# Reordered expert-tile pipeline: step order on the tensor, vector and scalar queues, hidden-transpose lag raised from two to three, first two scatter-add tiles peeled

A Trainium2 kernel in raw Bass, reviewed for correctness before it was run.

## The reference

~~~python
import numpy as np
import jax
import jax.numpy as jnp
def _softmax(x, axis=-1):
    return jax.nn.softmax(x, axis=axis)
def _gelu(x):
    return jax.nn.gelu(x, approximate=True)
def _silu(x):
    return jax.nn.silu(x)
def _sigmoid(x):
    return jax.nn.sigmoid(x)
def _layernorm(x, axis=-1, eps=1e-05):
    m = jnp.mean(x, axis=axis, keepdims=True)
    v = jnp.var(x, axis=axis, keepdims=True)
    return (x - m) / jnp.sqrt(v + eps)
def _scatter_add(tgt, idx, src, axis=0):
    return tgt.at[idx].add(src)
def _segment_sum(src, seg, n):
    return jax.ops.segment_sum(src, seg, n)
kernel_name = 'mk_xattn_ffn_d1_seqx_r8_581a45'
def setup_inputs(seed: int=0):
    np.random.seed(seed)
    _w = jnp.asarray
    def _rec_inputs():
        import jax
        import jax.numpy as jnp
        _rk = jax.random.key(seed)
        x = -0.000125 + 0.9999 * jax.random.normal(jax.random.fold_in(_rk, 1), (16, 128, 256), jnp.float32)
        _lenS = 128 - jax.random.randint(jax.random.fold_in(_rk, 7), (16,), 0, max(1, 128 // 4) + 1, jnp.int32)
        _lenS2 = 128 - jax.random.randint(jax.random.fold_in(_rk, 8), (16,), 0, max(1, 128 // 4) + 1, jnp.int32)
        _ctx_2048P = jax.random.normal(jax.random.fold_in(_rk, 11), (16, 16, 256), jnp.float32)
        _ctx_2048c = jax.random.dirichlet(jax.random.fold_in(_rk, 511), 0.3 * jnp.ones((16,), jnp.float32), (16, 128))
        _ctx_2048t = jnp.einsum('bsk,bkd->bsd', _ctx_2048c, _ctx_2048P)
        _ctx_2048t = _ctx_2048t * jax.lax.rsqrt(jnp.mean(jnp.square(_ctx_2048t)) + 1e-12) * 0.953939
        ctx_2048 = -1.52775e-05 + 0.999936 * (_ctx_2048t + 0.3 * jax.random.normal(jax.random.fold_in(_rk, 611), (16, 128, 256), jnp.float32))
        return (x, ctx_2048)
    x, ctx_2048 = _rec_inputs()
    def _L0_xattn_setup():
        import jax, jax.numpy as jnp
        import numpy as np
        B, DIM1, DIM2, LATENT, T = (16, 128, 128, 64, 256)
        LN_EPS = 1e-05
        key = jax.random.key(seed)
        ks = jax.random.split(key, 8)
        def xavier(k, shape):
            fan_out, fan_in = shape
            std = float(np.sqrt(2.0 / (fan_in + fan_out)))
            return jax.random.normal(k, shape, dtype=jnp.float32) * std
        return {'input1': jax.random.normal(ks[0], (B, DIM1, T), dtype=jnp.float32), 'input2': jax.random.normal(ks[1], (B, DIM2, T), dtype=jnp.float32), 'theta_w': xavier(ks[2], (LATENT, DIM2)), 'theta_b': jnp.zeros((LATENT,), jnp.float32), 'phi_w': xavier(ks[3], (LATENT, DIM1)), 'phi_b': jnp.zeros((LATENT,), jnp.float32), 'g_w': xavier(ks[4], (LATENT, DIM1)), 'g_b': jnp.zeros((LATENT,), jnp.float32), 'ln_gamma': jnp.ones((LATENT, T), jnp.float32), 'ln_beta': jnp.zeros((LATENT, T), jnp.float32), 'out_w': xavier(ks[5], (DIM2, LATENT)), 'out_b': jnp.zeros((DIM2,), jnp.float32)}
    _L0_xattn_all = _L0_xattn_setup()
    _L0_xattn_in = {k: v for k, v in _L0_xattn_all.items() if k in ('theta_w', 'theta_b', 'phi_w', 'phi_b', 'g_w', 'g_b', 'ln_gamma', 'ln_beta', 'out_w', 'out_b')}
    del _L0_xattn_all
    def _L0_ffn_setup():
        import jax, jax.numpy as jnp
        import numpy as np
        DIM = 256
        INTER = 176
        E = 16
        TOPK = 4
        G = 4
        TOPK_G = 2
        N_SHARED = 2
        SHARED_INTER = N_SHARED * INTER
        ROUTE_SCALE = 1.0
        def _moe_forward(x, Wg, W1, W3, W2, Ws1, Ws3, Ws2):
            B, S, D = x.shape
            xt = x.reshape(-1, D)
            T = xt.shape[0]
            scores = jax.nn.softmax(xt @ Wg.T, axis=-1)
            sg = scores.reshape(T, G, E // G)
            group_scores = sg.max(axis=-1)
            gidx = jax.lax.top_k(group_scores, TOPK_G)[1]
            gmask = jax.nn.one_hot(gidx, G, dtype=jnp.float32).sum(axis=1) > 0
            masked = jnp.where(gmask[:, :, None], sg, -jnp.inf).reshape(T, E)
            topi = jax.lax.top_k(masked, TOPK)[1]
            weights = jnp.take_along_axis(scores, topi, axis=1) * ROUTE_SCALE
            combine = jnp.zeros((T, E), xt.dtype).at[jnp.arange(T)[:, None], topi].add(weights)
            h = jax.nn.silu(jnp.einsum('td,eid->eti', xt, W1)) * jnp.einsum('td,eid->eti', xt, W3)
            expert_out = jnp.einsum('eti,edi->etd', h, W2)
            y = jnp.einsum('etd,te->td', expert_out, combine)
            z = jax.nn.silu(xt @ Ws1.T) * (xt @ Ws3.T) @ Ws2.T
            return (y + z).reshape(B, S, D)
        key = jax.random.key(seed)
        ks = jax.random.split(key, 8)
        s = 0.02
        x = jax.random.normal(ks[0], (1, 256, DIM), dtype=jnp.float32)
        Wg = jax.random.normal(ks[1], (E, DIM), dtype=jnp.float32) * s
        W1 = jax.random.normal(ks[2], (E, INTER, DIM), dtype=jnp.float32) * s
        W3 = jax.random.normal(ks[3], (E, INTER, DIM), dtype=jnp.float32) * s
        W2 = jax.random.normal(ks[4], (E, DIM, INTER), dtype=jnp.float32) * s
        Ws1 = jax.random.normal(ks[5], (SHARED_INTER, DIM), dtype=jnp.float32) * s
        Ws3 = jax.random.normal(ks[6], (SHARED_INTER, DIM), dtype=jnp.float32) * s
        Ws2 = jax.random.normal(ks[7], (DIM, SHARED_INTER), dtype=jnp.float32) * s
        return {'x': x, 'Wg': Wg, 'W1': W1, 'W3': W3, 'W2': W2, 'Ws1': Ws1, 'Ws3': Ws3, 'Ws2': Ws2}
    _L0_ffn_all = _L0_ffn_setup()
    _L0_ffn_in = {k: v for k, v in _L0_ffn_all.items() if k in ('Wg', 'W1', 'W3', 'W2', 'Ws1', 'Ws3', 'Ws2')}
    del _L0_ffn_all
    return {'x': x, 'ctx_2048': ctx_2048, 'L0_xattn_theta_w': _L0_xattn_in['theta_w'], 'L0_xattn_theta_b': _L0_xattn_in['theta_b'], 'L0_xattn_phi_w': _L0_xattn_in['phi_w'], 'L0_xattn_phi_b': _L0_xattn_in['phi_b'], 'L0_xattn_g_w': _L0_xattn_in['g_w'], 'L0_xattn_g_b': _L0_xattn_in['g_b'], 'L0_xattn_ln_gamma': _L0_xattn_in['ln_gamma'], 'L0_xattn_ln_beta': _L0_xattn_in['ln_beta'], 'L0_xattn_out_w': _L0_xattn_in['out_w'], 'L0_xattn_out_b': _L0_xattn_in['out_b'], 'L0_ffn_Wg': _L0_ffn_in['Wg'], 'L0_ffn_W1': _L0_ffn_in['W1'], 'L0_ffn_W3': _L0_ffn_in['W3'], 'L0_ffn_W2': _L0_ffn_in['W2'], 'L0_ffn_Ws1': _L0_ffn_in['Ws1'], 'L0_ffn_Ws3': _L0_ffn_in['Ws3'], 'L0_ffn_Ws2': _L0_ffn_in['Ws2']}
def reference(x, ctx_2048, L0_xattn_theta_w, L0_xattn_theta_b, L0_xattn_phi_w, L0_xattn_phi_b, L0_xattn_g_w, L0_xattn_g_b, L0_xattn_ln_gamma, L0_xattn_ln_beta, L0_xattn_out_w, L0_xattn_out_b, L0_ffn_Wg, L0_ffn_W1, L0_ffn_W3, L0_ffn_W2, L0_ffn_Ws1, L0_ffn_Ws3, L0_ffn_Ws2):
    import jax
    import jax.numpy as jnp
    def _L0_xattn_ref(input1, input2, theta_w, theta_b, phi_w, phi_b, g_w, g_b, ln_gamma, ln_beta, out_w, out_b):
        import jax, jax.numpy as jnp
        import numpy as np
        B, DIM1, DIM2, LATENT, T = (16, 128, 128, 64, 256)
        LN_EPS = 1e-05
        theta_x = jnp.einsum('ld,bdt->btl', theta_w, input2) + theta_b
        phi_x = jnp.einsum('ld,bdt->blt', phi_w, input1) + phi_b[:, None]
        scores = jnp.einsum('btl,bls->bts', theta_x, phi_x)
        p = jax.nn.softmax(scores, axis=-1)
        g_x = jnp.einsum('ld,bdt->btl', g_w, input1) + g_b
        t_x = jnp.einsum('bts,bsl->blt', p, g_x)
        mu = jnp.mean(t_x, axis=(1, 2), keepdims=True)
        var = jnp.var(t_x, axis=(1, 2), keepdims=True)
        h = (t_x - mu) * jax.lax.rsqrt(var + LN_EPS) * ln_gamma + ln_beta
        h = jax.nn.relu(h)
        w_t = jnp.einsum('ol,blt->bot', out_w, h) + out_b[None, :, None]
        return w_t + input2
    def _L0_ffn_ref(x, Wg, W1, W3, W2, Ws1, Ws3, Ws2):
        import jax, jax.numpy as jnp
        import numpy as np
        DIM = 256
        INTER = 176
        E = 16
        TOPK = 4
        G = 4
        TOPK_G = 2
        N_SHARED = 2
        SHARED_INTER = N_SHARED * INTER
        ROUTE_SCALE = 1.0
        def _moe_forward(x, Wg, W1, W3, W2, Ws1, Ws3, Ws2):
            B, S, D = x.shape
            xt = x.reshape(-1, D)
            T = xt.shape[0]
            scores = jax.nn.softmax(xt @ Wg.T, axis=-1)
            sg = scores.reshape(T, G, E // G)
            group_scores = sg.max(axis=-1)
            gidx = jax.lax.top_k(group_scores, TOPK_G)[1]
            gmask = jax.nn.one_hot(gidx, G, dtype=jnp.float32).sum(axis=1) > 0
            masked = jnp.where(gmask[:, :, None], sg, -jnp.inf).reshape(T, E)
            topi = jax.lax.top_k(masked, TOPK)[1]
            weights = jnp.take_along_axis(scores, topi, axis=1) * ROUTE_SCALE
            combine = jnp.zeros((T, E), xt.dtype).at[jnp.arange(T)[:, None], topi].add(weights)
            h = jax.nn.silu(jnp.einsum('td,eid->eti', xt, W1)) * jnp.einsum('td,eid->eti', xt, W3)
            expert_out = jnp.einsum('eti,edi->etd', h, W2)
            y = jnp.einsum('etd,te->td', expert_out, combine)
            z = jax.nn.silu(xt @ Ws1.T) * (xt @ Ws3.T) @ Ws2.T
            return (y + z).reshape(B, S, D)
        return _moe_forward(x, Wg, W1, W3, W2, Ws1, Ws3, Ws2)
    x = x + _L0_xattn_ref(_layernorm(x, axis=-1), ctx_2048, L0_xattn_theta_w, L0_xattn_theta_b, L0_xattn_phi_w, L0_xattn_phi_b, L0_xattn_g_w, L0_xattn_g_b, L0_xattn_ln_gamma, L0_xattn_ln_beta, L0_xattn_out_w, L0_xattn_out_b)
    x = x + _L0_ffn_ref(_layernorm(x, axis=-1), L0_ffn_Wg, L0_ffn_W1, L0_ffn_W3, L0_ffn_W2, L0_ffn_Ws1, L0_ffn_Ws3, L0_ffn_Ws2)
    return x
_drawn_inputs = setup_inputs
def setup_inputs(seed=0):
    import zlib
    import numpy as np
    out = dict(_drawn_inputs(seed))
    spreads = {'L0_xattn_theta_b': (0.0, 0.1),
     'L0_xattn_phi_b': (0.0, 2.0),
     'L0_xattn_g_b': (0.0, 0.1),
     'L0_xattn_ln_gamma': (1.0, 0.2),
     'L0_xattn_ln_beta': (0.0, 0.1),
     'L0_xattn_out_b': (0.0, 0.534)}
    factors = {'L0_ffn_Wg': 8.0,
     'L0_ffn_W1': 8.0,
     'L0_ffn_W3': 8.0,
     'L0_ffn_W2': 8.0,
     'L0_ffn_Ws1': 4.418,
     'L0_ffn_Ws3': 4.368,
     'L0_ffn_Ws2': 4.372}
    for name, (base, spread) in spreads.items():
        noise = np.random.default_rng([zlib.crc32(name.encode()), seed]).standard_normal(out[name].shape)
        drawn = base * np.exp(spread * noise) if base else spread * noise
        out[name] = jnp.asarray(drawn.astype(out[name].dtype))
    for name, factor in factors.items():
        out[name] = (out[name] * factor).astype(out[name].dtype)
    return out
~~~

## The kernel before

This version passed the check below.

Parts that the change does not touch are left out, as marked.

~~~python
from contextlib import ExitStack
import numpy as np
import concourse.bass as bass
from concourse import mybir
ALU = mybir.AluOpType
ACT = mybir.ActivationFunctionType
AX = mybir.AxisListType
F32 = mybir.dt.float32
F16 = mybir.dt.float16
I32 = mybir.dt.int32
U32 = mybir.dt.uint32
P = 128
B = 16
T = 256
L = 64
NE = 16
NU = NE + 2
NF = 176
FC = NF // 2
NG = 4
TOPG = 2
TOPK = 4
EPS = 1e-5
WS = 64.0
REGION = B * P + P
NT = (B * P * TOPK + NE * (P - 1)) // P + 1
NT += -NT % 4
SLOTS = NE * REGION
UP1 = 2 * NF
W13 = 2 * 2 * UP1
W2 = 2 * 2 * T
WU = W13 + W2
ROW32 = T + NE + 1
ROW = 2 * ROW32
TOKENS = B * P
COLS = {}
_at = 0
for _n, _w in (("ident", P), ("mean", P), ("lower", NG * NG), ("rank", TOPK * NE), ("carry", 4 * NE),
               ("base", NE), ("token", B), ("pad", 1), ("tau", NT), ("half", NE), ("gamma", 2 * L), ("beta", 2 * L), ("gb", 2 * L),
               ("thw", L), ("phw", L), ("gw", L), ("wg", 2 * NE), ("outw", P), ("outb", 1), ("thb", 1), ("phb", 1)):
    COLS[_n] = (_at, _at + _w)
    _at += _w
NCOLS = _at
def build(nc, x, ctx_in, params, halves, w13_in, w2_in, out):
    scatter_rows = nc.dram_tensor("slot_rows", (SLOTS + P, ROW32), F32, kind="Internal").ap()
    sums = [nc.dram_tensor(f"sums{j}", (TOKENS + P, T), F32, kind="Internal").ap() for j in range(2)]
    with ExitStack() as stack:
        def sb(name, shape, dt=F32):
            return stack.enter_context(nc.sbuf_tensor(name, shape, dt))
        def sem(name):
            return stack.enter_context(nc.semaphore(name))
# ... lines 52 to 56 left out
        def own_wait(eng):
            eng.nop(nofuse=True)
        par = sb("par", [P, NCOLS])
        hal = sb("hal", [P, 3 * P], F16)
# ... lines 61 to 65 left out
        ctx_all = sb("ctx_all", [P, B * T])
        rows32 = sb("rows_all", [P, B * ROW32])
        rows_all = rows32[:, :].bitcast(F16)
        xT_all = sb("xT_all", [P, B * 4 * P], F16)
        w = sb("w", [P, NU * WU], F16)
        wst13 = sb("wst13", [P, 2, 2 * UP1])
        wst2 = sb("wst2", [FC, 2, 2 * T])
# ... lines 73 to 100 left out
        Q = 4
# ... lines 102 to 120 left out
        base = sb("base", [P, NE])
        pad_rows = sb("pad_rows", [P, ROW32])
        zero_sum = sb("zero_sum", [P, T])
        slot = sb("slot", [P, Q * NE])
# ... lines 125 to 134 left out
        ntc = sb("ntc", [P, NE])
        te = sb("te", [1, NT])
        tst0 = sb("tst0", [1, NT])
        trow = sb("trow", [1, NT])
        tval = sb("tval", [1, NT])
        row_i = sb("row_i", [1, NT], I32)
        exp_e = sb("exp_e", [1, NT], I32)
        exp_i = sb("exp_i", [1, NT], I32)
        silu = sb("silu", [P, 2, NF])
        hid = sb("hid", [P, 2, NF])
        hh = sb("hh", [P, 2, 2 * NF], F16)
        hT = sb("hT", [FC, 2, 4 * P], F16)
        m = NT * NE
        ind, indc = ctx_all[0:1, 0:m], ctx_all[0:1, m:2 * m]
        RING = 4
        META = NE + 1
        _at = [0]
        def reuse(n):
            _at[0] += n
            assert _at[0] <= B * T
            return ctx_all[:, _at[0] - n:_at[0]]
        meta = reuse(NT * META)
        xg32 = reuse(RING * ROW32)
        xg = xg32.bitcast(F16).rearrange("p (j c) -> p j c", j=RING)
        xg32 = xg32.rearrange("p (j c) -> p j c", j=RING)
        xT = reuse(2 * 2 * P).bitcast(F16).rearrange("p (j c) -> p j c", j=2)
        y_sb = reuse(2 * T).rearrange("p (j c) -> p j c", j=2)
        part = xT_all[:, :].bitcast(F32).rearrange("p (j b t) -> p j b t", j=2, t=T)
        idx = sb("idx", [P, 2], U32)
        bank = [stack.enter_context(nc.psum_tensor(f"bank{i}", [P, 512], F32)) for i in range(8)]
        TP, GP, SP_, PT, TS, HO, XB, LB = [b[:, :] for b in bank]
        XB16 = XB.bitcast(F16)[:, 0:4 * P]
        par_in, ctx_in_s, wst_in0, wst_in1 = sem("par_in"), sem("ctx_loaded"), sem("wst_in0"), sem("wst_in1")
        x_in = [sem(f"x_in{i}") for i in range(4)]
        wst_in = [wst_in0, wst_in1]
        names = ("stat_done aggr_done r1_eps r1_done wg_hi wg_lo base_set xn_ready xc_ready tp_mm thph_ready g_mm g_ready s_mm max_ready "
                 "p_ready pt_mm pt_ready rs_ready t_mm tx_ready ts_done ta_done tmv_ready st_mm gmv_done vneg_ready "
                 "v_done trs_ready hc_done hpre_ready ht_mm hr_ready o_mm xr_ready st2_done mv2_ready v2_done "
                 "r2_ready xn2_ready hi_ready lo_ready xt_mm xt_ready l_mm lg_ready wh_ready wl_ready "
                 "route_z route_e route_v sel_ready pre_mm pre_read slot_ready scattered zero_set counts_ready "
                 "table_v table_ready tails_in gathered_all out_written acc_v sums_zero meta_set idx_set hidden_used").split()
        S = {n: sem(n) for n in names}
        part_in = [sem(f"part_in{n}") for n in range(2)]
        acc_done = sem("acc_done")
        FFN = "xt_mm xt_ready up_mm silu_ready h_ready hhi_ready hlo_ready ht_mm hT_ready dn_mm y_ready".split()
        SH = {n: sem(f"sh_{n}") for n in FFN}
        EX = {n: sem(f"ex_{n}") for n in FFN}
        LAG = {"xg_in": 0, "xt_ready": 1, "hlo_ready": 2, "hT_ready": 3}
        RS = {n: [sem(f"ex_{n}{m}") for m in range(RING)] for n in LAG}
        def ring_count(name, t, rel=None):
            if isinstance(t, int):
                return 16 * (t // RING + 1) + (16 if t % RING >= RING - LAG[name] else 0)
            m = rel % RING
            return 4 * (t - m) + 16 + (16 if m >= RING - LAG[name] else 0)
        y_out = [sem("y_out0"), sem("y_out1")]
        FIRST, LAST = 4, 16
        STEPS = B + 2
        def pipeline(eng, step):
            for s in range(FIRST):
                step(s, s)
            with eng.Fori(FIRST, LAST - 3, 4) as i:
                for v in range(4):
                    step(i + v, v)
            for s in range(LAST, STEPS):
                step(s, s % 4)
        def does(s, lag):
            return not isinstance(s, int) or 0 <= s - lag < B
        def routes(s, v):
            return v == 1 and (not isinstance(s, int) or s >= 5)
        def expert_pipeline(eng, step, lags=3):
            for s in range(RING):
                step(s, s, None)
            with eng.Fori(RING, NT - RING + 1, RING) as i:
                r = eng.snap(4 * i + 16)
                for v in range(RING):
                    step(i + v, v, r)
            for s in range(NT, NT + lags):
                step(s, s % RING, None)
        def has(s, lag):
            return not isinstance(s, int) or 0 <= s - lag < NT
        def shared_pipeline(eng, step):
            for u in range(2):
                step(0, u)
            with eng.Fori(1, B) as b:
                for u in range(2):
                    step(b, u)
            for u in range(2):
# ... lines 222 to 224 left out
        U, H, Y = [TP, GP], [SP_, PT], [TS, HO]
        X16 = [b.bitcast(F16)[:, 0:4 * P] for b in (XB, LB)]
        H16 = [h.bitcast(F16)[0:FC, 0:4 * P] for h in H]
        block = stack.enter_context(nc.Block())
        @block.sync
        def _(sp):
# ... lines 231 to 243 left out
            for e in range(2):
                load_weights(e, e)
            with sp.Fori(2, NU - 1, 2) as e:
                load_weights(e, 0)
                load_weights(e + 1, 1)
# ... lines 249 to 253 left out
            sp.wait_ge(S["counts_ready"], 1)
            with sp.Fori(0, NE) as e:
                n = sp.value_load(cnt_i[0:1, span(e, 1)], min_val=0, max_val=TOKENS)
                sp.dma_start(scatter_rows[bass.ds(e * REGION + n, P), :], pad_rows[:, :]).then_inc(S["tails_in"], 16)
            sp.wait_ge(S["tails_in"], 16 * (NE + 1))
            sp.wait_ge(S["scattered"], 16 * B * TOPK)
            sp.wait_ge(S["table_ready"], 1)
            def load_tile(t, v):
                if not isinstance(t, int) or t >= RING:
                    sp.wait_ge(RS["xt_ready"][v], ring_count("xt_ready", t - RING, v))
                r = sp.value_load(row_i[0:1, span(t, 1)], min_val=0, max_val=SLOTS)
                sp.dma_start(xg32[:, v, :], scatter_rows[bass.ds(r, P), :]).then_inc(RS["xg_in"][v], 16)
            for t in range(RING):
                load_tile(t, t)
            with sp.Fori(RING, NT - RING + 1, RING) as t:
                for v in range(RING):
                    load_tile(t + v, v)
            for j in range(2):
                sp.wait_ge(y_out[j], 8 * NT)
            sv = [a[0:TOKENS, :].rearrange("(b p) t -> p b t", p=P) for a in sums]
            ov = out.rearrange("b p t -> p b t")
            CB = 4
# ... lines 276 to 286 left out
        def _(act):
            A = nc.scalar.activation
            act.wait_ge(par_in, 32)
            def weights_high(s, v):
                j = v % 2
                act.wait_ge(wst_in[j], 16 * s + 32 - 16 * j)
                A(w[:, span(s * WU, 2 * UP1)], wst13[:, j, :], ACT.Copy, scale=WS)
                A(w[0:FC, span(s * WU + W13, 2 * T)], wst2[:, j, :], ACT.Copy, scale=WS).then_inc(S["wh_ready"], 1)
            def theta_phi(b, j):
                act.wait_ge(S["tp_mm"], b + 1)
# ... lines 297 to 311 left out
            def relu(b, j):
                act.wait_ge(S["ht_mm"], b + 1)
                wait(act, S["o_mm"], b - 1)
                A(hr[:, j, :], HO[0:L, 0:T], ACT.Relu).then_inc(S["hr_ready"], 1)
            def high(b, j):
                act.wait_ge(S["xn2_ready"], b + 1)
                A(rows_all[:, span(b * ROW, T)], xn2[:, j, :], ACT.Copy).then_inc(S["hi_ready"], 1)
            def step(s, v):
                if does(s, 0):
                    theta_phi(s, v % 2)
                if does(s, 2):
                    high(s - 2, v % 2)
                if does(s, 0):
                    exps(s, v % 2)
                if does(s, 1):
                    relu(s - 1, (v + 1) % 2)
                if does(s, 0):
                    copy_pT(s, v % 2)
                weights_high(s, v)
                if routes(s, v):
                    act.wait_ge(S["route_z"], s - 1)
                    A(qe[:, :], qz[:, :], ACT.Exp).then_inc(S["route_e"], 4)
            pipeline(act, step)
            def gate(G, n, j):
                act.wait_ge(G["up_mm"], n + 1)
                A(silu[:, j, :], U[j][:, 0:NF], ACT.Silu, scale=1 / WS).then_inc(G["silu_ready"], 1)
            def hidden_high(G, n, j):
                act.wait_ge(G["h_ready"], n + 1)
                wait(act, G["ht_mm"], n - 1)
                A(hh[:, j, 0:NF], hid[:, j, :], ACT.Copy).then_inc(G["hhi_ready"], 1)
            def sstep(b, u):
                n = 2 * b + u
                if shared(n, 0):
                    gate(SH, n, u)
                    hidden_high(SH, n, u)
            shared_pipeline(act, sstep)
            def estep(s, v, r):
                k = (v + 1) % 2
                if has(s, 1):
                    gate(EX, s - 1, k)
                if has(s, 3):
                    t = s - 3
                    e = act.value_load(exp_e[0:1, span(t, 1)], min_val=0, max_val=NE - 1)
                    act.wait_ge(EX["dn_mm"], t + 1)
                    wait(act, y_out[k], 8 * (t - k))
                    A(y_sb[:, k, :], Y[k][:, 0:T], ACT.Copy, scale=meta[:, span(t * META + e, 1)]).then_inc(EX["y_ready"], 1)
                if has(s, 1):
                    hidden_high(EX, s - 1, k)
            expert_pipeline(act, estep)
        @block.tensor
        def _(pe):
            mm, tr = nc.tensor.matmul, nc.tensor.transpose
            ident = c("ident")
            pe.wait_ge(par_in, 32)
            pe.wait_ge(ctx_in_s, 16)
            def project(b, j):
                wait(pe, S["thph_ready"], b)
                mm(TP[0:L, 0:T], c("thw"), ctx_all[:, span(b * T, T)], start=True, stop=True)
                pe.wait_ge(S["xn_ready"], b + 1)
                mm(TP[0:L, T:2 * T], c("phw"), xn[:, j, :], start=True, stop=True).then_inc(S["tp_mm"], 1)
                wait(pe, S["g_ready"], b)
                for h in range(2):
                    i = mm(GP[:, h * L:(h + 1) * L], xn[:, j, h * P:(h + 1) * P], c("gw"), start=True, stop=True)
                i.then_inc(S["g_mm"], 1)
            def scores(b, j):
                pe.wait_ge(S["thph_ready"], b + 1)
                wait(pe, S["p_ready"], b)
                for h in range(2):
                    i = mm(SP_[:, h * T:(h + 1) * T], th[:, j, h * P:(h + 1) * P], ph[:, j, :], start=True, stop=True)
                i.then_inc(S["s_mm"], 1)
            def transpose_p(b, j):
                pe.wait_ge(S["p_ready"], b + 1)
                wait(pe, S["pt_ready"], b)
                for h in range(2):
                    for k in range(2):
                        i = tr(PT[:, k * T + h * P:k * T + h * P + P], p_sb[:, j, h * T + k * P:h * T + k * P + P], ident)
                i.then_inc(S["pt_mm"], 1)
            def attend(b, j):
                pe.wait_ge(S["pt_ready"], b + 1)
                pe.wait_ge(S["g_ready"], b + 1)
                wait(pe, S["gmv_done"], b)
                for h in range(2):
                    for k in range(2):
                        i = mm(TS[:, h * L:(h + 1) * L], pT[:, j, k * T + h * P:k * T + h * P + P],
                               g_sb[:, j, k * L:(k + 1) * L], start=k == 0, stop=k == 1)
                i.then_inc(S["t_mm"], 1)
            def mean_all(b, j):
                pe.wait_ge(S["tmv_ready"], b + 1)
                mm(TS[:, 2 * L:2 * L + 2], c("mean"), tmv[:, j, :], start=True, stop=True).then_inc(S["st_mm"], 1)
            def transpose_h(b, j):
                pe.wait_ge(S["hpre_ready"], b + 1)
                wait(pe, S["xr_ready"], b)
                own_wait(pe)
                for h in range(2):
                    i = tr(HO[0:L, h * P:(h + 1) * P], hpre[:, j, h * L:(h + 1) * L], ident)
                i.then_inc(S["ht_mm"], 1)
            def project_out(b, j):
                pe.wait_ge(S["hr_ready"], b + 1)
                mm(HO[:, T:2 * T], c("outw", L), hr[:, j, :], start=True, stop=True).then_inc(S["o_mm"], 1)
            def transpose_rows(b):
                pe.wait_ge(S["lo_ready"], b + 1)
                wait(pe, S["xt_ready"], b)
                for k in range(4):
                    i = tr(XB16[:, k * P:(k + 1) * P], rows_all[:, span(b * ROW + k * P, P)], ident16)
                i.then_inc(S["xt_mm"], 1)
            def router(b, u):
                pe.wait_ge(S["xt_ready"], b + 1)
                wait(pe, S["lg_ready"], b)
                if u == 0 and (not isinstance(b, int) or b > 0):
# ... lines 421 to 460 left out
            pipeline(pe, step)
            def up(done, j, xt, wcol):
                for k in range(2):
                    for wpart, part in ((0, 0), (0, 1), (1, 0)):
                        i = mm(U[j][:, 0:UP1], xt(2 * part + k), w[:, span(wcol + (2 * wpart + k) * UP1, UP1)],
                               start=k == 0 and (wpart, part) == (0, 0), stop=k == 1 and wpart == 1)
                i.then_inc(done, 1)
            def transpose_hidden(done, j):
                for k in range(4):
                    i = tr(H16[j][:, k * P:(k + 1) * P], hh[:, j, k * FC:(k + 1) * FC], ident16)
                i.then_inc(done, 1)
            def down(done, j, y, wcol, start, stop):
                for k in range(2):
                    for wpart, part in ((0, 0), (0, 1), (1, 0)):
                        i = mm(y[:, 0:T], hT[:, j, (2 * part + k) * P:(2 * part + k + 1) * P],
                               w[0:FC, span(wcol + W13 + (2 * wpart + k) * T, T)],
                               start=start and k == 0 and (wpart, part) == (0, 0), stop=stop and k == 1 and wpart == 1)
                i.then_inc(done, 1)
            pe.wait_ge(S["wl_ready"], NU)
            for n in ("thph_ready", "g_ready", "p_ready", "pt_ready", "gmv_done", "xr_ready", "xt_ready", "pre_read"):
                pe.wait_ge(S[n], B)
            def sstep(b, u):
                n = 2 * b + u
                if shared(n, 0):
                    wait(pe, SH["h_ready"], n - 1)
                    up(SH["up_mm"], u, lambda k: xT_all[:, span((b * 4 + k) * P, P)], (NE + u) * WU)
                if shared(n, 1):
                    pe.wait_ge(SH["hlo_ready"], n)
                    wait(pe, SH["hT_ready"], n - 2)
                    transpose_hidden(SH["ht_mm"], 1 - u)
                if shared(n, 2):
                    if u == 0:
                        wait(pe, SH["y_ready"], b - 1)
                    pe.wait_ge(SH["hT_ready"], n - 1)
                    down(SH["dn_mm"], u, Y[0], (NE + u) * WU, start=u == 0, stop=u == 1)
            shared_pipeline(pe, sstep)
            pe.wait_ge(S["table_ready"], 1)
            pe.wait_ge(SH["y_ready"], B)
            def estep(s, v, r):
                k = (v + 1) % 2
                def ready(name, lag):
                    t = s - lag
                    pe.wait_ge(RS[name][(v - lag) % RING], ring_count(name, t) if r is None else r)
                if has(s, 3):
                    e = pe.value_load(exp_i[0:1, span(s - 3, 1)], min_val=0, max_val=(NE - 1) * WU)
                    ready("hT_ready", 3)
                    down(EX["dn_mm"], k, Y[k], e, start=True, stop=True)
                if has(s, 0):
                    ready("xg_in", 0)
                    for q in range(4):
                        i = tr(X16[v % 2][:, q * P:(q + 1) * P], xg[:, v, q * P:(q + 1) * P], ident16)
                    i.then_inc(EX["xt_mm"], 1)
                if has(s, 1):
                    e = pe.value_load(exp_i[0:1, span(s - 1, 1)], min_val=0, max_val=(NE - 1) * WU)
                    ready("xt_ready", 1)
                    up(EX["up_mm"], k, lambda q: xT[:, k, q * P:(q + 1) * P], e)
                if has(s, 2):
                    ready("hlo_ready", 2)
                    transpose_hidden(EX["ht_mm"], v % 2)
            expert_pipeline(pe, estep)
        @block.vector
        def _(dve):
            V = nc.vector
            rows3d = rows32[:, :].rearrange("p (b c) -> p b c", c=ROW32)
            rows3 = lambda a, n: a[:, :].rearrange("p (q e) -> p q e", e=n)
            for b in range(B):
                if b % 4 == 0:
                    dve.wait_ge(x_in[b // 4], 16)
                V.bn_stats(st1[:, b, :], x_all[:, b * T:(b + 1) * T]).then_inc(S["stat_done"], 1)
            for b in range(B):
                dve.wait_ge(S["stat_done"], b + 1)
                V.bn_aggr(mv1[:, b, :], st1[:, b, :]).then_inc(S["aggr_done"], 1)
            dve.wait_ge(par_in, 32)
            for name, lag in LAG.items():
                for m in range(RING - lag, RING):
                    dve.sem_inc(RS[name][m], 16)
            V.memset(pad_rows[:, :], 0.0).then_inc(S["meta_set"], 1)
            V.memset(zero_sum[:, :], 0.0)
            V.tensor_copy(rows3d[:, :, ROW32 - 1:ROW32], c("token").unsqueeze(2))
            dve.wait_ge(S["meta_set"], 1)
            V.tensor_copy(pad_rows[:, ROW32 - 1:ROW32], c("pad")).then_inc(S["zero_set"], 1)
            V.tensor_scalar(wg16[:, :, 0:NE], c("wg").rearrange("p (k e) -> p k e", e=NE), WS, None, ALU.mult).then_inc(S["wg_hi"], 1)
            V.tensor_copy(base[:, :], c("base")).then_inc(S["base_set"], 1)
            dve.wait_ge(S["wg_hi"], 1)
            V.scalar_tensor_tensor(wg16[:, :, NE:2 * NE], c("wg").rearrange("p (k e) -> p k e", e=NE), WS,
                                   wg16[:, :, 0:NE], ALU.mult, ALU.subtract).then_inc(S["wg_lo"], 1)
            dve.wait_ge(S["r1_done"], 1)
            def normalise(b, j):
                wait(dve, S["g_mm"], b - 1)
                V.tensor_scalar(xn[:, j, :], x_all[:, span(b * T, T)], mv1[:, span(b, 1), 0:1].rearrange("p a c -> p (a c)"),
                                r1[:, span(b, 1)], ALU.subtract, ALU.mult).then_inc(S["xn_ready"], 1)
            def values(b, j):
                dve.wait_ge(S["g_mm"], b + 1)
                wait(dve, S["t_mm"], b - 1)
                V.tensor_tensor(g_sb[:, j, :], GP[:, 0:2 * L], c("gb"), ALU.add).then_inc(S["g_ready"], 1)
            def row_max(b, j):
                dve.wait_ge(S["s_mm"], b + 1)
                wait(dve, S["p_ready"], b - 1)
                V.tensor_reduce(nmax[:, j, :], SP_.rearrange("p (h t) -> p h t", h=2), AX.X, ALU.max, negate=True).then_inc(S["max_ready"], 1)
            def latent(b, j):
                dve.wait_ge(S["p_ready"], b + 1)
# ... lines 562 to 582 left out
            def latent_out(b, j):
                dve.wait_ge(S["hc_done"], b + 1)
                dve.wait_ge(S["trs_ready"], b + 1)
                wait(dve, S["ht_mm"], b - 1)
                V.scalar_tensor_tensor(hpre[:, j, :], hc[:, j, :], trs[:, j:j + 1], c("beta"), ALU.mult, ALU.add).then_inc(S["hpre_ready"], 1)
            def residual(b, j):
# ... lines 589 to 609 left out
            def copy_xT(b):
                dve.wait_ge(S["xt_mm"], b + 1)
                V.tensor_copy(xT_all[:, span(b * 4 * P, 4 * P)], XB16).then_inc(S["xt_ready"], 1)
            def logits(b, u):
                dve.wait_ge(S["l_mm"], b + 1)
                V.tensor_scalar(lg[:, u * NE:(u + 1) * NE], LB[:, u * NE:(u + 1) * NE], 1 / WS, None, ALU.mult).then_inc(S["lg_ready"], 1)
            def weights_low(s, v):
                j = v % 2
                dve.wait_ge(S["wh_ready"], s + 1)
                V.scalar_tensor_tensor(w[:, span(s * WU + 2 * UP1, 2 * UP1)], wst13[:, j, :], WS,
                                       w[:, span(s * WU, 2 * UP1)], ALU.mult, ALU.subtract)
                V.scalar_tensor_tensor(w[0:FC, span(s * WU + W13 + 2 * T, 2 * T)], wst2[:, j, :], WS,
                                       w[0:FC, span(s * WU + W13, 2 * T)], ALU.mult, ALU.subtract).then_inc(S["wl_ready"], 1)
            RV = 28
            def route(s):
# ... lines 625 to 688 left out
                v4 = onev[:, :].rearrange("p (q k e) -> p q k e", q=Q, k=TOPK)
                by_k = lambda a: rows3(a, NE).unsqueeze(2).broadcast_to([P, Q, TOPK, NE])
                V.tensor_tensor(k4, by_k(cum), c("rank").rearrange("p (k e) -> p k e", k=TOPK).unsqueeze(1).broadcast_to([P, Q, TOPK, NE]),
                                ALU.is_equal).then_inc(S["route_v"], 1)
# ... lines 693 to 749 left out
            c3 = indc.rearrange("p (t e) -> p t e", e=NE)
            ends = ntc[0:1, :].unsqueeze(1).broadcast_to([1, NT, NE])
            link(V.tensor_tensor(i3, ends, c("tau", 1).unsqueeze(2).broadcast_to([1, NT, NE]), ALU.is_le))
            link(V.tensor_reduce(te[:, :], i3, AX.X, ALU.add))
            link(V.tensor_tensor(c3, i3, ends, ALU.mult))
            link(V.tensor_reduce(tst0[:, :], c3, AX.X, ALU.max))
            link(V.tensor_tensor(trow[:, :], c("tau", 1), tst0[:, :], ALU.subtract))
            link(V.tensor_scalar(trow[:, :], trow[:, :], float(P), None, ALU.mult))
            link(V.tensor_scalar(tval[:, :], te[:, :], float(NE), None, ALU.is_lt))
            link(V.tensor_tensor(trow[:, :], trow[:, :], tval[:, :], ALU.mult))
            link(V.scalar_tensor_tensor(trow[:, :], te[:, :], float(REGION), trow[:, :], ALU.mult, ALU.add))
            link(V.tensor_tensor(te[:, :], te[:, :], tval[:, :], ALU.mult))
            link(V.tensor_copy(row_i[:, :], trow[:, :]))
            V.tensor_copy(exp_e[:, :], te[:, :])
            V.tensor_scalar(exp_i[:, :], te[:, :], float(WU), None, ALU.mult).then_inc(S["table_ready"], 1)
            def hidden(G, n, j):
                dve.wait_ge(G["silu_ready"], n + 1)
                V.scalar_tensor_tensor(hid[:, j, :], U[j][:, NF:UP1], 1 / WS, silu[:, j, :], ALU.mult, ALU.mult).then_inc(G["h_ready"], 1)
            def hidden_low(G, n, j, done, by):
                dve.wait_ge(G["hhi_ready"], n + 1)
                V.tensor_tensor(hh[:, j, NF:2 * NF], hid[:, j, :], hh[:, j, 0:NF], ALU.subtract).then_inc(done, by)
            def copy_hT(G, n, j, done, by):
                dve.wait_ge(G["ht_mm"], n + 1)
                wait(dve, G["dn_mm"], n - 1)
                V.tensor_copy(hT[:, j, :], H16[j]).then_inc(done, by)
            def sstep(b, u):
                n = 2 * b + u
                if shared(n, 0):
                    hidden(SH, n, u)
                if shared(n, 1):
                    copy_hT(SH, n - 1, 1 - u, SH["hT_ready"], 1)
                if shared(n, 0):
                    hidden_low(SH, n, u, SH["hlo_ready"], 1)
                if u == 1 and shared(n, 2):
                    dve.wait_ge(SH["dn_mm"], n - 1)
                    xs = x_all[:, span((b - 1) * T, T)]
                    V.scalar_tensor_tensor(xs, Y[0][:, 0:T], 1 / WS, xs, ALU.mult, ALU.add).then_inc(SH["y_ready"], 1)
            shared_pipeline(dve, sstep)
            def estep(s, v, r):
                k = (v + 1) % 2
                if has(s, 0):
                    dve.wait_ge(EX["xt_mm"], s + 1)
                    V.tensor_copy(meta[:, span(s * META, META)], xg32[:, v, T:ROW32])
                    wait(dve, EX["up_mm"], s - 1)
                    V.tensor_copy(xT[:, v % 2, :], X16[v % 2]).then_inc(RS["xt_ready"][v], 16)
                if has(s, 1):
                    hidden(EX, s - 1, k)
                if has(s, 2):
                    copy_hT(EX, s - 2, v % 2, RS["hT_ready"][(v - 2) % RING], 16)
                if has(s, 1):
                    hidden_low(EX, s - 1, k, RS["hlo_ready"][(v - 1) % RING], 16)
            expert_pipeline(dve, estep)
            CB = 4
            for n in range(B // CB):
                dve.wait_ge(part_in[n % 2], 32 * (n // 2 + 1))
                xs = x_all[:, CB * n * T:CB * (n + 1) * T]
                pj = [part[:, j, CB * (n % 2):CB * (n % 2) + CB, :].rearrange("p b t -> p (b t)") for j in range(2)]
                V.scalar_tensor_tensor(xs, pj[0], 1 / WS, xs, ALU.mult, ALU.add).then_inc(S["acc_v"], 1)
                dve.wait_ge(S["acc_v"], n + 1)
                V.scalar_tensor_tensor(xs, pj[1], 1 / WS, xs, ALU.mult, ALU.add).then_inc(acc_done, 1)
        @block.gpsimd
        def _(pool):
            G = nc.gpsimd
            pool.wait_ge(par_in, 32)
            pool.wait_ge(S["aggr_done"], B)
            G.tensor_scalar(r1[:, :], mv1[:, :, 1:2].rearrange("p b c -> p (b c)"), EPS, None, ALU.add).then_inc(S["r1_eps"], 1)
            pool.wait_ge(S["r1_eps"], 1)
            G.tensor_tensor(r1[:, :], r1[:, :], c("half"), ALU.pow).then_inc(S["r1_done"], 1)
            pool.wait_ge(ctx_in_s, 16)
            half = c("half")[:, 0:1]
            for s in range(STEPS + 1):
                if does(s, 0):
                    b = s
                    pool.wait_ge(S["xn_ready"], b + 1)
                    xs = x_all[:, b * T:(b + 1) * T]
                    G.tensor_tensor(xs, xs, ctx_all[:, b * T:(b + 1) * T], ALU.add).then_inc(S["xc_ready"], 1)
                if does(s, 1):
                    b = s - 1
                    j = b % 2
                    pool.wait_ge(S["vneg_ready"], b + 1)
                    wait(pool, S["hpre_ready"], b - 1)
                    G.tensor_scalar(vpos[:, j:j + 1], vneg[:, j:j + 1], -1.0, EPS, ALU.mult, ALU.add).then_inc(S["v_done"], 1)
                    pool.wait_ge(S["v_done"], b + 1)
                    G.tensor_tensor(trs[:, j:j + 1], vpos[:, j:j + 1], half, ALU.pow).then_inc(S["trs_ready"], 1)
                    pool.wait_ge(S["mv2_ready"], b + 1)
                    wait(pool, S["xn2_ready"], b - 1)
                    G.tensor_scalar(v2[:, j:j + 1], mv2[:, j, 1:2], EPS, None, ALU.add).then_inc(S["v2_done"], 1)
                    pool.wait_ge(S["v2_done"], b + 1)
                    G.tensor_tensor(r2[:, j:j + 1], v2[:, j:j + 1], half, ALU.pow).then_inc(S["r2_ready"], 1)
                if s >= 6:
                    b = s - 6
                    if b % 4 == 0:
                        pool.wait_ge(S["slot_ready"], b + 4)
                    for k in range(TOPK):
                        G.indirect_dma_start(scatter_rows, bass.IndirectOffsetOnAxis(ap=slot_k[:, b * TOPK + k:b * TOPK + k + 1], axis=0),
                                             rows32[:, b * ROW32:(b + 1) * ROW32], None).then_inc(S["scattered"], 16)
            for b in range(STEPS + 1 - 6, B):
                if b % 4 == 0:
                    pool.wait_ge(S["slot_ready"], b + 4)
                for k in range(TOPK):
                    G.indirect_dma_start(scatter_rows, bass.IndirectOffsetOnAxis(ap=slot_k[:, b * TOPK + k:b * TOPK + k + 1], axis=0),
                                         rows32[:, b * ROW32:(b + 1) * ROW32], None).then_inc(S["scattered"], 16)
            pool.wait_ge(S["sums_zero"], 32)
            def add_tile(t, j):
                pool.wait_ge(EX["y_ready"], t + 1)
                wait(pool, y_out[j], 8 * (t - j))
                G.tensor_copy(idx[:, j:j + 1], meta[:, span(t * META + NE, 1)]).then_inc(S["idx_set"], 1)
                pool.wait_ge(S["idx_set"], t + 1)
                own_wait(pool)
                G.indirect_dma_start(sums[j], bass.IndirectOffsetOnAxis(ap=idx[:, j:j + 1], axis=0),
                                     y_sb[:, j, :], None, compute_op=ALU.add).then_inc(y_out[j], 16)
            with pool.Fori(0, NT - 1, 2) as t:
                add_tile(t, 0)
                add_tile(t + 1, 1)
def constants():
    k = np.arange(P)
    tile = lambda a: np.broadcast_to(np.asarray(a, np.float32).reshape(1, -1), (P, np.asarray(a).size))
    g = np.arange(NG)
    return {
        "ident": np.eye(P, dtype=np.float32),
        "mean": np.full((P, P), 1.0 / P, np.float32),
        "lower": tile(g[None, :] < g[:, None]),
        "rank": tile(np.repeat(np.arange(1, TOPK + 1), NE)),
        "carry": tile(np.tile(np.arange(NE) > 0, 4)),
        "base": tile(np.arange(NE) * REGION),
        "token": (k[:, None] + P * np.arange(B)[None, :]).astype(np.float32),
        "pad": (TOKENS + k[:, None]).astype(np.float32),
        "tau": tile(np.arange(NT)),
        "half": np.full((P, NE), -0.5, np.float32),
    }, np.concatenate([np.eye(P), k[:, None] < k[None, :], np.ones((P, P))], 1).astype(np.float16)
def kernel(x, ctx_2048, L0_xattn_theta_w, L0_xattn_theta_b, L0_xattn_phi_w, L0_xattn_phi_b, L0_xattn_g_w,
           L0_xattn_g_b, L0_xattn_ln_gamma, L0_xattn_ln_beta, L0_xattn_out_w, L0_xattn_out_b, L0_ffn_Wg,
           L0_ffn_W1, L0_ffn_W3, L0_ffn_W2, L0_ffn_Ws1, L0_ffn_Ws3, L0_ffn_Ws2):
    import concourse.bacc as bacc
    from concourse.bass_utils import run_bass_kernel_spmd
    f = lambda a: np.asarray(a)
    consts, halves = constants()
    def rows(a):
        full = np.zeros((P, a.shape[1]), np.float32)
        full[:a.shape[0]] = a
        return full
    latent = lambda a: f(a).T.reshape(2, P, L).transpose(1, 0, 2).reshape(P, 2 * L)
    consts.update({
        "gamma": latent(L0_xattn_ln_gamma), "beta": latent(L0_xattn_ln_beta),
        "gb": np.broadcast_to(np.tile(f(L0_xattn_g_b), 2), (P, 2 * L)),
        "thw": f(L0_xattn_theta_w).T, "phw": f(L0_xattn_phi_w).T, "gw": f(L0_xattn_g_w).T,
        "wg": f(L0_ffn_Wg).T.reshape(2, P, NE).transpose(1, 0, 2).reshape(P, 2 * NE),
        "outw": rows(f(L0_xattn_out_w).T), "outb": f(L0_xattn_out_b).reshape(P, 1),
        "thb": rows(f(L0_xattn_theta_b).reshape(L, 1)), "phb": rows(f(L0_xattn_phi_b).reshape(L, 1)),
    })
    params = np.concatenate([consts[n] for n in COLS], 1)
# ... lines 901 to 910 left out
    args = [nc.dram_tensor(n, a.shape, mybir.dt.from_np(a.dtype), kind="ExternalInput").ap() for n, a in arrays.items()]
    out = nc.dram_tensor("out_dram", (B, P, T), F32, kind="ExternalOutput").ap()
# ... lines 913 to 916 left out
~~~

## The change

The change reschedules the software pipeline over the 80 expert tiles so that each engine meets its ready work first. The hidden transpose moves from lag 2 to lag 3 and runs just ahead of the up-projection, so the PSUM copy of `hT` can proceed while the tensor engine does the up-projection and the input transposes, before the down-projection needs it. The scalar engine makes the high half of the hidden activations before it scales the tile's output, which shortens the path to `hidden_low`. The ring counts follow through `LAG`, and the first two pool tiles are peeled out of the loop.

~~~diff
--- before.py
+++ after.py
@@ -178,9 +178,9 @@
         acc_done = sem("acc_done")
         FFN = "xt_mm xt_ready up_mm silu_ready h_ready hhi_ready hlo_ready ht_mm hT_ready dn_mm y_ready".split()
         SH = {n: sem(f"sh_{n}") for n in FFN}
         EX = {n: sem(f"ex_{n}") for n in FFN}
-        LAG = {"xg_in": 0, "xt_ready": 1, "hlo_ready": 2, "hT_ready": 3}
+        LAG = {"xg_in": 0, "xt_ready": 1, "hlo_ready": 3, "hT_ready": 3}
         RS = {n: [sem(f"ex_{n}{m}") for m in range(RING)] for n in LAG}
         def ring_count(name, t, rel=None):
             if isinstance(t, int):
                 return 16 * (t // RING + 1) + (16 if t % RING >= RING - LAG[name] else 0)
@@ -348,16 +348,16 @@
             def estep(s, v, r):
                 k = (v + 1) % 2
                 if has(s, 1):
                     gate(EX, s - 1, k)
+                if has(s, 1):
+                    hidden_high(EX, s - 1, k)
                 if has(s, 3):
                     t = s - 3
                     e = act.value_load(exp_e[0:1, span(t, 1)], min_val=0, max_val=NE - 1)
                     act.wait_ge(EX["dn_mm"], t + 1)
                     wait(act, y_out[k], 8 * (t - k))
                     A(y_sb[:, k, :], Y[k][:, 0:T], ACT.Copy, scale=meta[:, span(t * META + e, 1)]).then_inc(EX["y_ready"], 1)
-                if has(s, 1):
-                    hidden_high(EX, s - 1, k)
             expert_pipeline(act, estep)
         @block.tensor
         def _(pe):
             mm, tr = nc.tensor.matmul, nc.tensor.transpose
@@ -501,23 +501,23 @@
                 def ready(name, lag):
                     t = s - lag
                     pe.wait_ge(RS[name][(v - lag) % RING], ring_count(name, t) if r is None else r)
                 if has(s, 3):
-                    e = pe.value_load(exp_i[0:1, span(s - 3, 1)], min_val=0, max_val=(NE - 1) * WU)
-                    ready("hT_ready", 3)
-                    down(EX["dn_mm"], k, Y[k], e, start=True, stop=True)
+                    ready("hlo_ready", 3)
+                    transpose_hidden(EX["ht_mm"], k)
+                if has(s, 1):
+                    e = pe.value_load(exp_i[0:1, span(s - 1, 1)], min_val=0, max_val=(NE - 1) * WU)
+                    ready("xt_ready", 1)
+                    up(EX["up_mm"], k, lambda q: xT[:, k, q * P:(q + 1) * P], e)
                 if has(s, 0):
                     ready("xg_in", 0)
                     for q in range(4):
                         i = tr(X16[v % 2][:, q * P:(q + 1) * P], xg[:, v, q * P:(q + 1) * P], ident16)
                     i.then_inc(EX["xt_mm"], 1)
-                if has(s, 1):
-                    e = pe.value_load(exp_i[0:1, span(s - 1, 1)], min_val=0, max_val=(NE - 1) * WU)
-                    ready("xt_ready", 1)
-                    up(EX["up_mm"], k, lambda q: xT[:, k, q * P:(q + 1) * P], e)
-                if has(s, 2):
-                    ready("hlo_ready", 2)
-                    transpose_hidden(EX["ht_mm"], v % 2)
+                if has(s, 3):
+                    e = pe.value_load(exp_i[0:1, span(s - 3, 1)], min_val=0, max_val=(NE - 1) * WU)
+                    ready("hT_ready", 3)
+                    down(EX["dn_mm"], k, Y[k], e, start=True, stop=True)
             expert_pipeline(pe, estep)
         @block.vector
         def _(dve):
             V = nc.vector
@@ -786,17 +786,17 @@
                     V.scalar_tensor_tensor(xs, Y[0][:, 0:T], 1 / WS, xs, ALU.mult, ALU.add).then_inc(SH["y_ready"], 1)
             shared_pipeline(dve, sstep)
             def estep(s, v, r):
                 k = (v + 1) % 2
+                if has(s, 3):
+                    copy_hT(EX, s - 3, k, RS["hT_ready"][(v - 3) % RING], 16)
+                if has(s, 1):
+                    hidden(EX, s - 1, k)
                 if has(s, 0):
                     dve.wait_ge(EX["xt_mm"], s + 1)
-                    V.tensor_copy(meta[:, span(s * META, META)], xg32[:, v, T:ROW32])
                     wait(dve, EX["up_mm"], s - 1)
-                    V.tensor_copy(xT[:, v % 2, :], X16[v % 2]).then_inc(RS["xt_ready"][v], 16)
-                if has(s, 1):
-                    hidden(EX, s - 1, k)
-                if has(s, 2):
-                    copy_hT(EX, s - 2, v % 2, RS["hT_ready"][(v - 2) % RING], 16)
+                    V.tensor_copy(xT[:, v % 2, :], X16[v % 2])
+                    V.tensor_copy(meta[:, span(s * META, META)], xg32[:, v, T:ROW32]).then_inc(RS["xt_ready"][v], 16)
                 if has(s, 1):
                     hidden_low(EX, s - 1, k, RS["hlo_ready"][(v - 1) % RING], 16)
             expert_pipeline(dve, estep)
             CB = 4
@@ -857,9 +857,11 @@
                 pool.wait_ge(S["idx_set"], t + 1)
                 own_wait(pool)
                 G.indirect_dma_start(sums[j], bass.IndirectOffsetOnAxis(ap=idx[:, j:j + 1], axis=0),
                                      y_sb[:, j, :], None, compute_op=ALU.add).then_inc(y_out[j], 16)
-            with pool.Fori(0, NT - 1, 2) as t:
+            for t in range(2):
+                add_tile(t, t)
+            with pool.Fori(2, NT - 1, 2) as t:
                 add_tile(t, 0)
                 add_tile(t + 1, 1)
 def constants():
     k = np.arange(P)
~~~

## The check

The check is the build for the chip, then a run in the instruction-level simulator with its race detector on. The run must end, and the outputs must be finite and agree with the reference within bounds. The ways it can end:

A. it passes
B. a data race: two accesses to the same memory (SBUF, PSUM or DRAM) that nothing orders, a PSUM bank conflict among them
C. a semaphore race: a wait that different increments can meet, or an increment or clear that is not ordered with a wait and can change what the wait sees
D. deadlock or hang: instructions wait on each other for ever, whether the build finds the cycle, the simulator stops, or the run times out
E. NaN or inf turns up in an output or on the way
F. wrong values: finite, but they differ from the reference by more than the check allows
G. a read of memory that was never written or still holds another tile's data, or an access out of bounds
H. the build refuses the kernel: no space, an operand or instruction that the hardware rules do not allow, or a check of the builder such as low-precision accumulation
I. the chip stops the program with an error

## The review, before the run

`NT` is 10224 // 128 + 1 = 80. Steps 0..3 are peeled, the loop covers 4..79, and the tail is 80, 81, 82. Tail steps run only the stages that `has` allows.

**Ring semaphores.** `hlo_ready` now has lag 3 in both `LAG` and `ready("hlo_ready", 3)`. Slots 1..3 get the initial 16. In the loop, `r = 4*i + 16` is right for v = 3 (slot 0, no credit) and for v < 3 (previous round plus credit). At the tail, tile 79 waits for 16*20+16, which matches. `hT_ready` is incremented in slot `(v - 3) % RING` for tile s-3. Safe.

**Deadlock.** In step s, PE does transpose(s-3), up(s-1), input transpose(s), down(s-3). DVE does `copy_hT(s-3)`, `hidden(s-1)`, xT(s), `hidden_low(s-1)`. ACT does gate(s-1), high(s-1), output(s-3). Every wait looks to an earlier step or to an earlier place in the same step. `hidden_high` wants `ht_mm >= s-2`, which PE gives at the top of step s. No cycle.

**xT, X16, xg, meta.** `xt_ready` moved onto the `meta` copy, the later of the two DVE instructions, so it covers both. The kernel already relies on such coverage in `weights_low`. X16 is rewritten after up(s-1) waited for `xt_ready(s-1)`. xT waits for `up_mm >= s-1`. Safe.

**U banks.** up(s-1) reuses the bank of tile s-3, after `ready("hlo_ready", 3)` in the same step. That follows both the gate and `hidden` reads. Safe.

**H16, hT, hh, hid, silu.** H16 is protected by `hT_ready(s-5)`, hT by `wait(dve, G["dn_mm"], n - 1)`, and hh by `wait(act, G["ht_mm"], n - 1)`. hid and silu are protected by `hhi_ready` and `h_ready`. Safe.

**Pool.** The peel covers t = 0, 1 and the loop 2..79. `idx_set` and the `8 * (t - j)` waits still count correctly.

**Y banks (TS, HO).** This is the place that deserves the least trust. `down` writes `Y[k]`; ACT reads it in `A(y_sb[:, k, :], Y[k][:, 0:T], ...)`. PE never waits on `EX["y_ready"]`, so protection comes only through other chains.

- Before the change, ACT read Y(s-3) and then ran `hidden_high(s-1)`. `hhi_ready(s-1)`, `hlo_ready(s-1)`, the transpose and `hT_ready(s-1)` therefore carried that read to down(s-1), the next writer of the same bank.
- Now `hidden_high(s-1)` comes before the Y read, so that chain no longer covers it.
- In steady state another chain replaces it. down(s-1) runs in step s+2 and waits for `hT_ready(s-1)`, made at the top of DVE step s+2. DVE step s+1 ran `hidden(s)`, which waited for `silu_ready(s)`. That is ACT step s+1, after the Y read of step s.
- This chain needs a gate for tile s, so s < 80.

At the tail, tile 77 is read from `Y[1]` by ACT at the end of step 80, after gate(79) and `hidden_high(79)`. ACT step 81 has no gate, since `has(81, 1)` is false.

PE writes `Y[1]` again with down(79) in step 82. Its guards are:
- `hlo_ready(79)`, which reaches back only to `hidden_high(79)`, before the read;
- `hT_ready(79)`, whose DVE history is `copy_hT(78)` and `hidden_low(79)`, plus waits on `ht_mm` and `dn_mm >= 78`, both PE signals.

Nothing joins the read of tile 77 to that write. The read can also be held back, since it waits for `y_out[1] >= 608`, the scatter-add of tile 75. For down(78), `hT_ready(78)` follows `hidden(79)`, so gate(79) in ACT step 80 covers tile 76. Only the last tile is exposed.

In simulated time the read probably finishes first, so values would likely be right. A detector that asks for ordering should still report PE write against ACT read in bank HO; the Trainium skill's PSUM page likewise says to guard PSUM by bank and quadrant.

**Numerics.** The arithmetic is unchanged.

Chances: A 0.19, B 0.74, C 0.02, D 0.02, E 0.00, F 0.02, G 0.01, H 0.00, I 0.00.

Forecast: B

## The result

The version failed with a data race.

~~~text
PsumBankConflict: PSUM bank conflict (core 0): PE WRITE(bank5) and the earlier Activation READ(bank5) both use PSUM bank 5, partitions 0-31, and nothing orders them: the earlier instruction is Activation instruction #454 and engine PE is only synchronized with Activation instructions through #453. Two engines may not access one 2048-byte PSUM bank within the same 32-partition quadrant at the same time, reads included and whether or not their bytes overlap (here partitions 0-127 on Activation and 0-127 on PE): the bank is one single-ported RAM per partition and the hardware does not arbitrate. On trn2 the NEFF runs to completion and NRT reports TRAINIUM_NC_ERROR_TYPE_PSUM_COLLISION (NRT_EXEC_COMPLETED_WITH_ERR, code 1004), a colliding read can return corrupted data and a colliding Activation or DVE write is mostly dropped; measured for every pairing of a PE write, an Activation read or write and a DVE read or write in one block, clean across quadrants and across banks. Order the two with a semaphore wait, or put them on different banks. (neuron-cc's scheduler fences such pairs, in a pass concourse does not run; Tile serializes the accesses to each PSUM bank.)
Prior Instruction I-805 : ACT Activation out=[dt.float32@ctx_all_set+3220:[[4096, 128], [1, 256]]] in=[dt.float32@bank5_set:[[512, 128], [1, 256]], 0, dt.float32@ctx_all_set:R[Activation_tmp_803][[4096, 128], [1, 1]], 0] func=ActivationFunctionType.Copy  update:S[ex_y_ready]++1
Current Instruction I-2397 :  PE Matmult out=[dt.float32@bank5_set:[[512, 128], [1, 256]]] in=[dt.float16@w_set:R[PE_tmp_2395][[43776, 88], [1, 256]], dt.float16@hT_set+512:[[1024, 88], [1, 128]]] start_tensor_calc=True stop_tensor_calc=False tile_size=(128, 128) tile_position=(0, 0) 
~~~

## The repair

A later version passed the same check. Against the failing version:

~~~diff
--- before.py
+++ after.py
@@ -510,18 +510,20 @@
                     up(EX["up_mm"], k, lambda q: xT[:, k, q * P:(q + 1) * P], e)
                 if has(s, 0):
                     ready("xg_in", 0)
                     for q in range(4):
                         i = tr(X16[v % 2][:, q * P:(q + 1) * P], xg[:, v, q * P:(q + 1) * P], ident16)
                     i.then_inc(EX["xt_mm"], 1)
                 if has(s, 3):
                     e = pe.value_load(exp_i[0:1, span(s - 3, 1)], min_val=0, max_val=(NE - 1) * WU)
                     ready("hT_ready", 3)
+                    if r is None and s >= NT:
+                        pe.wait_ge(EX["y_ready"], s - 4)
                     down(EX["dn_mm"], k, Y[k], e, start=True, stop=True)
             expert_pipeline(pe, estep)
         @block.vector
         def _(dve):
             V = nc.vector
             rows3d = rows32[:, :].rearrange("p (b c) -> p b c", c=ROW32)
             rows3 = lambda a, n: a[:, :].rearrange("p (q e) -> p q e", e=n)
             for b in range(B):
                 if b % 4 == 0:
~~~

## Why

**The lines.** `down` writes `Y[k]`, where `Y` is `[TS, HO]`; `HO` is `bank5`. The scalar engine reads it in `A(y_sb[:, k, :], Y[k][:, 0:T], ACT.Copy, ...)` and increments `EX["y_ready"]`. In the expert pipeline the tensor engine never waits on `EX["y_ready"]`, so whether it may write the bank again was always inferred through other semaphores.

**The chain before the change.** In scalar step s the read of tile s-3 came first and `hidden_high(EX, s - 1, k)` second. `hidden_high` led to `hhi_ready`, `hlo_ready`, the hidden transpose, `hT_ready` and then `down` of tile s-1. That is the next writer of the same bank, so its wait implied the earlier read, in the tail as well.

**What the change did.** It moved `hidden_high(s-1)` in front of the read, so that chain now ends one scalar instruction too early. Most trips keep a substitute:
- `down(s-1)` in step s+2 waits for `hT_ready(s-1)`.
- The vector engine makes that after `hidden` of tile s.
- `hidden` of tile s waits for `gate` of tile s, which scalar step s+1 issues after the read in step s.

The substitute needs tile s to exist. `NT` is 80 and the tail is steps 80, 81 and 82.

**The failing pair.**
- In step 80, v = 0 and k = 1. The scalar engine runs gate(79), `hidden_high(79)`, then the read of tile 77 from `Y[1]`.
- In step 81, `has(81, 1)` is false, so no gate follows that read.
- In step 82, v = 2 and k = 1. The tensor engine writes tile 79 into `Y[1]`.
- Its waits reach no scalar work later than `hidden_high(79)`, the instruction just before the read.

The message fits this. It names bank 5, the read as #454 and synchronization "through #453". The read's output at `ctx_all_set+3220` is `y_sb` with j = 1 (1360 + 1092 + 512 + 256). The write's operand `hT_set+512` is `hT` with j = 1.

The message prints no trip number. The repair supplies that evidence: a wait active only for `s >= NT` was enough.

**The other tail writes.** down(77) in step 80 and down(78) in step 81 are still ordered, through gate(78) and gate(79).

**The repair.** The curing line is `pe.wait_ge(EX["y_ready"], s - 4)`. At step 82 it asks for 78, which is the increment carried by the read of tile 77. It stands before `down`, so the write cannot start until that read is complete. This is a real order between the two accesses, not a silenced report.

At steps 80 and 81 the same line asks for 76 and 77, which by the chain above already hold, so those two waits look redundant. The guard `r is None and s >= NT` leaves the loop body untouched and keeps the substitute chain there. The repair contains nothing else.

**Not settled.** Restoring the old scalar order, with the read before `hidden_high`, should also close the gap; not run. The message does not show whether the read and the write would have overlapped in time. The raised `LAG`, the `xt_ready` increment moved to the `meta` copy and the peeled pool tiles stayed as they were in the passing version, so they are not the fault.

## On a chip

It could do harm. The Trainium skill's PSUM page says the hardware does not arbitrate a tensor-engine write against a scalar-engine read in one bank and quadrant at the same time: the run ends with status 1004 and the read may return wrong data. By the code, a read late enough would also scale tile 79's result as tile 77's; nothing shown tells whether the timing on a chip would bring the two together.

## The review in hindsight

The review named the exact fault and the right letter. The deciding step was to ask what joins each reader of a `Y` bank to its next writer, after noting "PE never waits on `EX["y_ready"]`". It rebuilt the old chain through `hidden_high(s-1)`, saw that the reorder cut it, and found the substitute chain through the next tile's gate.

It then did not stop at the steady state. "This chain needs a gate for tile s, so s < 80" led to step 82 and to the pair of tile 77's read and tile 79's write, in bank HO. It also separated down(78), still covered by gate(79), from down(79). The repair, whose wait is active only in the tail, agrees with this.

Its remark that in simulated time the read "probably finishes first" was an estimate: the message calls the read the earlier access but gives no times, and the repair does not bear on it. The forecast did not depend on it.

## What to carry to other kernels

When instructions on one queue are reordered, list for every PSUM bank the read that must precede the next write, and ask whether its protection was a direct wait or only queue order ahead of some other signalling instruction. Moving the signal in front of the read removes that protection even if no semaphore count changes. Walk the drain steps separately: a chain that runs through a later tile's stage vanishes when there is no later tile. Here a wait on the reader's own completion semaphore before the write, with the count worked out for the last trips, closed the gap.
